# A change to a kernel

A Trainium2 kernel in raw Bass. Each change is traced through the code before it is run; then its result is given, and at the end why.

## The inputs

From the reference program:

~~~python
kernel_name = 'mk_gnn_preln_d1_gnn_r64_586c95'
~~~

The reference program's inputs, by name, type and shape:

~~~text
x: float32 [100000, 160]
src: int32 [25000]
dst: int32 [25000]
edge_attr_3: float32 [25000, 3]
edge_attr_64: float32 [25000, 64]
L0_gnn_W_skip0: float32 [64, 96]
L0_gnn_W_skip1: float32 [32, 32]
L0_gnn_W_nl0: float32 [64, 64]
L0_gnn_W_nl1: float32 [32, 32]
L0_gnn_W_fc1: float32 [64, 64]
L0_gnn_W_fc2: float32 [64, 224]
L0_gnn_W_out_s: float32 [96, 96]
L0_gnn_W_out_v: float32 [128, 32]
~~~

## The kernel

This version passes the check below. Parts that the changes do not touch are left out, as marked.

~~~python
from contextlib import ExitStack
import concourse.bass as bass
from concourse import mybir
ALU = mybir.AluOpType
ACT = mybir.ActivationFunctionType
F32 = mybir.dt.float32
F16 = mybir.dt.float16
BF16 = mybir.dt.bfloat16
I32 = mybir.dt.int32
AX_X = mybir.AxisListType.X
P = 128
EPS = 1e-5
def gnn_layer(nc, x, src, dst, edge_vec, edge_feat_t, w_skip0, w_skip1, w_nl0, w_nl1,
              w_fc1, w_fc2, w_out_s, w_out_v, out):
    N, F = x.shape
    S = w_skip0.shape[0]
    V = w_skip1.shape[0]
    SG = w_skip0.shape[1]
    W = w_fc2.shape[1]
    Z = SG + 3 * V
    assert (S, V, F, SG, W) == (64, 32, 160, 96, 224)
    ET, NT = src.shape
    GE = 4
    NG = NT // GE
    EF = w_fc1.shape[0]
    assert NT % GE == 0 and NT % 8 == 0
    G = 8
    MN = P * G
    NM = -(-N // MN)
    LAST_P = (N - (NM - 1) * MN) // G
    assert N % G == 0
    BPM = G // 2
    NB = NM * BPM
    CAP = P
    MW = 200
    LOCAL, NODE = Z, Z + 1
    TP = 2 * P + 3 * V
    CORE = GE * 64
    TS = 256
    messages = nc.dram_tensor("messages", (1 + ET * NT, MW), F32).ap()
    with ExitStack() as ctx:
        def sb(name, shape, dt=F32):
            return ctx.enter_context(nc.sbuf_tensor(name, shape, dt))
        def sem(name):
            return ctx.enter_context(nc.semaphore(name))
# ... lines 46 to 51 left out
        iota_slot = sb("iota_slot", [P, CAP], F16)
# ... lines 53 to 64 left out
        row_no = sb("row_no", [ET, 1])
        vec = sb("vec", [ET, NT, 3])
        vec_sq = sb("vec_sq", [ET, NT, 3])
        vec_d2 = sb("vec_d2", [ET, NT])
        vec_r = sb("vec_r", [ET, NT])
        half_nt = sb("half_nt", [ET, NT])
        hat = sb("hat", [ET, NT, 4])
        slots_i = sb("slots_i", [CAP, NB], I32)
        tab_row = sb("tab_row", [CAP, NB])
# ... lines 74 to 81 left out
        wo_a = sb("wo_a", [P, V + SG])
        wo_b = sb("wo_b", [P, SG + 3 * V])
        wo_c = sb("wo_c", [3 * V, 3 * V])
        BR = 8
        bin_hot = sb("bin_hot", [ET, BR, NB], BF16)
        rank_junk = sb("rank_junk", [ET, 2, NB], BF16)
        rank = sb("rank", [ET, BR])
        off_slot = sb("off_slot", [ET, GE, CAP])
        slot_t = sb("slot_t", [ET, GE, CAP], BF16)
        slot_r = sb("slot_r", [ET, GE, CAP], BF16)
        D = 4
        msg = sb("msg", [ET, 2, GE, V + MW])
        hu = sb("hu", [ET, GE, 3, V])
        zeros_w = sb("zeros_w", [ET, P])
        row0 = sb("row0", [1, MW])
        with ExitStack() as msg_ctx:
            def sb_msg(name, shape, dt=F32):
                return msg_ctx.enter_context(nc.sbuf_tensor(name, shape, dt))
            dst_g = sb_msg("dst_g", [ET, D, GE], I32)
# ... lines 101 to 118 left out
        RC = 10
        NC = NT // RC
        CREDIT = 2 * RC
        again = sb("again", [ET, 2, RC, MW])
        rel = sb("rel", [ET, 2, RC])
        macro_base = sb("macro_base", [ET, 1])
        iota_key = sb("iota_key", [ET, MN])
        key_hot = sb("key_hot", [ET, 2, MN])
        U = 4
        RP = 1
        xb = sb("xb", [P, U, G, F])
        n_stat = sb("n_stat", [P, U, G, 6])
        n_sum = sb("n_sum", [P, U, 5, G])
        n_rstd = sb("n_rstd", [P, U, G])
        n_bias = sb("n_bias", [P, U, G])
        nn = sb("nn", [P, 2, 2, F, 4])
        slot_m = sb("slot_m", [P, U, BPM], I32)
        mg = sb("mg", [P, U, BPM, MW])
        hot = sb("hot", [P, 2, BPM, 2 * P])
# ... lines 138 to 142 left out
        s_w = sem("s_w")
        s_clr = sem("s_clr")
        s_const = sem("s_const")
        s_pc = sem("s_pc")
        s_dc = sem("s_dc")
        s_tab = sem("s_tab")
        s_r = sem("s_r")
        s_wready = sem("s_wready")
        s_row0 = sem("s_row0")
        s_held = sem("s_held")
        b_hot = sem("b_hot")
        b_pre = sem("b_pre")
        b_rank = sem("b_rank")
        b_off = sem("b_off")
        b_slot = sem("b_slot")
        b_row = sem("b_row")
        b_const = sem("b_const")
        b_tab = sem("b_tab")
# ... lines 161 to 207 left out
                self.mul = sem(f"{name}_mul")
                self.res = [sem(f"{name}_res{h}") for h in range(2)]
                self.st = [sem(f"{name}_st{u}") for u in range(U)]
        main = Nodes("n")
        redo = Nodes("r")
        r_iota = sem("r_iota")
        r_key = sem("r_key")
# ... lines 215 to 218 left out
        weight_loads = [(wfc2[0:EF, :], w_fc2), (wfc2[EF:2 * EF, :], w_fc2)]
# ... lines 220 to 236 left out
        def wait(eng, s, value):
            if not (isinstance(value, int) and value <= 0):
                eng.wait_ge(s, value)
        def earlier(q, b, depth, per):
            return q // depth * per if isinstance(q, int) else (q - b) * (per // depth)
        def edge_tiles(eng, body):
            def round_b(q):
                for k in range(BR):
                    body(q * BR + k, k)
            round_b(0)
            with eng.Fori(1, NT // BR - 1) as q:
                round_b(q)
            round_b(NT // BR - 1)
        def tile_exists(t):
            return not isinstance(t, int) or 0 <= t < NT
        def groups(eng, body):
            loops = (NG - 3 - D) // D
            for q in range(D):
                body(q, q % D)
            with eng.Fori(0, loops) as r:
                for b in range(D):
                    body(D * r + (D + b), b)
            for q in range(D * (loops + 1), NG + 3):
                body(q, q % D)
        def within(q):
            return not isinstance(q, int) or 0 <= q < NG
        def chunks(eng, body):
            with eng.Fori(0, NC // 2) as r:
                body(2 * r, 0)
                body(2 * r + 1, 1)
        def macros(eng, body):
            full = (NM - 4 - U) // U
            for i in range(U):
                body(i, i % U)
            with eng.Fori(0, full) as r:
                for u in range(U):
                    body(U * r + (U + u), u)
            for i in range(U + U * full, NM):
                body(i, i % U)
        def macro_exists(i):
            return not isinstance(i, int) or 0 <= i < NM
        with ExitStack() as psum_ctx:
            def ps(name, shape, dt=F32):
                return psum_ctx.enter_context(nc.psum_tensor(name, shape, dt))
# ... lines 281 to 298 left out
            def _(sp):
# ... lines 300 to 303 left out
                for to, of in weight_loads:
                    sp.dma_start(to, of).then_inc(s_w, 16)
                sp.dma_start(messages[0:1, :], row0[:, :]).then_inc(s_row0, 16)
                def store_msgs(p, b):
                    sp.wait_ge(e_fix, p + 1)
                    rows = messages[bass.ds(p * (GE * ET) + 1, GE * ET), :]
                    sp.dma_start(rows.rearrange("(t p) c -> p t c", p=ET), msg[:, b, :, V:V + MW]).then_inc(e_st[b], 16)
                def load_f(q, c):
                    wait(sp, e_h1, q - 1)
                    sp.dma_start(ef[:, c, :], edge_feat_t[bass.ds(q * (2 * EF), 2 * EF), :]).then_inc(e_f[c], 16)
                load_f(0, 0)
                def round_e(q, b):
                    if within(q + 1):
                        load_f(q + 1, 1 - b % 2)
                    if within(q - 3):
                        store_msgs(q - 3, 1 - b % 2)
                groups(sp, round_e)
                def nodes(n, every):
                    def load_x(i, u):
                        rows = x[bass.ds(i * MN, MN), :].rearrange("(p g) f -> p g f", g=G)
                        sp.dma_start(xb[:, u, :, :], rows).then_inc(n.x[u], 16)
                    def load_last(u):
                        rows = x[(NM - 1) * MN:N, :].rearrange("(p g) f -> p g f", g=G)
                        sp.dma_start(xb[0:LAST_P, u, :, :], rows).then_inc(n.x[u], 16)
                    def store_o(i, u):
                        sp.wait_ge(n.res[0], i + 1)
                        sp.wait_ge(n.res[1], i + 1)
                        if isinstance(i, int) and i == NM - 1:
                            rows = out[(NM - 1) * MN:N, :].rearrange("(p g) f -> p g f", g=G)
                            sp.dma_start(rows, ob[0:LAST_P, u, :, :]).then_inc(n.st[u], 16)
                        else:
                            rows = out[bass.ds(i * MN, MN), :].rearrange("(p g) f -> p g f", g=G)
                            sp.dma_start(rows, ob[:, u, :, :]).then_inc(n.st[u], 16)
                    load_x(0, 0)
                    load_x(1, 1)
                    load_x(2, 2)
                    def round_n(i, u):
                        if macro_exists(i - 1):
                            store_o(i - 1, (u + 3) % U)
                        if isinstance(i, int) and i + 3 == NM - 1:
                            load_last((u + 3) % U)
                        elif macro_exists(i + 3):
                            load_x(i + 3, (u + 3) % U)
                        if every:
                            def chunk(k, b):
                                sp.wait_ge(r_used, RC * (i * NC + k - 1) + CREDIT)
                                rows = messages[bass.ds(k * (RC * ET) + 1, RC * ET), :]
                                sp.dma_start(again[:, b, :, :], rows.rearrange("(t p) c -> p t c", p=ET)
                                             ).then_inc(r_m[b], 16)
                            chunks(sp, chunk)
                    macros(sp, round_n)
                    store_o(NM - 1, (NM - 1) % U)
                    for u in range(U):
                        sp.wait_ge(n.st[u], 16 * len(range(u, NM, U)))
                nodes(main, False)
                sp.wait_ge(b_fin, 1)
                with sp.If(sp.value_load(most_i[0:1, 0:1]) > CAP):
                    nodes(redo, True)
            @block.gpsimd
            def _(pool):
                pool.memset(neg_half[:], -0.5).then_inc(s_const, 1)
                pool.memset(half_nt[:], -0.5).then_inc(s_const, 1)
                pool.memset(ident[:], 0.0).then_inc(s_pc, 1)
                pool.memset(tri_before[:], 0.0).then_inc(s_pc, 1)
                pool.memset(tri_rest[:], 0.0).then_inc(s_pc, 1)
                pool.iota(iota_i[:], pattern=[[1, 512]], base=0, channel_multiplier=0).then_inc(s_const, 1)
                pool.iota(row_i[:], pattern=[[1, 1]], base=1, channel_multiplier=1).then_inc(s_const, 1)
                pool.wait_ge(s_pc, 3)
                pool.affine_select(out=ident[:], in_=ident[:], compare_op=ALU.not_equal, fill=1.0, base=0,
                                   pattern=[[-1, P]], channel_multiplier=1).then_inc(s_const, 1)
                pool.affine_select(out=tri_before[:], in_=tri_before[:], compare_op=ALU.is_ge, fill=1.0, base=0,
                                   pattern=[[-1, ET]], channel_multiplier=1).then_inc(s_const, 1)
                pool.affine_select(out=tri_rest[:], in_=tri_rest[:], compare_op=ALU.is_gt, fill=1.0, base=0,
                                   pattern=[[1, ET]], channel_multiplier=-1).then_inc(s_const, 1)
                def tile_b(t, k):
                    wait(pool, b_tab, t - GE + 1)
                    pool.wait_ge(b_rank, t + 1)
                    pool.sem_inc(s_held, 1)
                    pool.tensor_scalar(slot_r[:, k % GE, :], iota_slot[0:ET, :], rank[:, k:k + 1], row_no[:, 0:1],
                                       ALU.is_equal, ALU.mult).then_inc(b_row, 1)
                pool.wait_ge(b_const, 1)
                edge_tiles(pool, tile_b)
                pool.wait_ge(s_tab, 1)
                pool.tensor_tensor(vec_r[:], vec_d2[:], half_nt[:], ALU.pow).then_inc(s_r, 1)
                def gathers(q, b):
                    wait(pool, e_norm, q - D + 1)
                    pool.tensor_copy(dst_g[:, b, :], dst_i[:, bass.ds(q * GE, GE)]).then_inc(e_idx, 1)
                    pool.wait_ge(e_idx, q + 1)
                    pool.sem_inc(s_held, 1)
                    for t in range(GE):
                        pool.indirect_dma_start(xg[:, b, t, :], None, x[:, :],
                                                bass.IndirectOffsetOnAxis(ap=dst_g[:, b, t:t + 1], axis=0)
                                                ).then_inc(e_x[b], 16)
                def scales(q, b):
                    pool.wait_ge(e_var, q + 1)
                    pool.tensor_tensor(e_rstd[:, b, :], e_sum[:, b, 4, :], neg_half[0:ET, 0:GE], ALU.pow).then_inc(e_pw, 1)
                    pool.wait_ge(e_pw, q + 1)
                    pool.tensor_tensor(e_bias[:, b, :], e_sum[:, b, 2, :], e_rstd[:, b, :], ALU.mult).then_inc(e_ln, 1)
                pool.wait_ge(s_in, 48)
                for q in range(3):
                    gathers(q, q)
                scales(0, 0)
                scales(1, 1)
                def round_e(q, b):
                    if within(q + 3):
                        gathers(q + 3, (b + 3) % D)
                    if within(q + 2):
                        scales(q + 2, (b + 2) % D)
                    if within(q - 1):
                        p = q - 1
                        h = hat[:, bass.ds(p * GE, GE), :]
                        pool.wait_ge(e_t1, p + 1)
                        wait(pool, e_tp, p)
                        pool.tensor_tensor(cr_a[:, :, 0:2, :], w4xv[:, :, 1:3, :],
                                           h[:, :, 2:4].unsqueeze(3).to_broadcast((ET, GE, 2, V)), ALU.mult)
                        pool.tensor_tensor(cr_a[:, :, 2, :], w4xv[:, :, 0, :],
                                           h[:, :, 1:2].to_broadcast((ET, GE, V)), ALU.mult).then_inc(e_gp, 1)
                groups(pool, round_e)
                def nodes(n, every):
                    def fetch(i, u):
                        wait(pool, n.z, 2 * (i - U) + 2)
                        pool.tensor_copy(slot_m[:, u, :], slots_i[:, bass.ds(i * BPM, BPM)]).then_inc(n.idx, 1)
                        pool.wait_ge(n.idx, i + 1)
                        pool.sem_inc(s_held, 1)
                        for k in range(BPM):
                            pool.indirect_dma_start(mg[:, u, k, :], None, messages[:, :],
                                                    bass.IndirectOffsetOnAxis(ap=slot_m[:, u, k:k + 1], axis=0)
                                                    ).then_inc(n.g[u], 16)
                    def ln_n(i, u):
                        pool.wait_ge(n.var, i + 1)
                        pool.tensor_tensor(n_rstd[:, u, :], n_sum[:, u, 4, :], neg_half[:, :], ALU.pow).then_inc(n.pw, 1)
                        pool.wait_ge(n.pw, i + 1)
                        pool.tensor_tensor(n_bias[:, u, :], n_sum[:, u, 2, :], n_rstd[:, u, :], ALU.mult).then_inc(n.ln, 1)
                    if not every:
                        fetch(0, 0)
                        fetch(1, 1)
                    ln_n(0, 0)
                    ln_n(1, 1)
                    def residual(i, u):
                        pool.wait_ge(n.mul, 2 * i + 1)
                        pool.tensor_tensor(ob[:, u, 0:RP, :], ob[:, u, 0:RP, :], xb[:, u, 0:RP, :], ALU.add).then_inc(n.res[0], 1)
                    def round_n(i, u):
                        if macro_exists(i - 1):
                            residual(i - 1, (u + 3) % U)
                        if macro_exists(i + 2):
                            if not every:
                                fetch(i + 2, (u + 2) % U)
                            ln_n(i + 2, (u + 2) % U)
                    macros(pool, round_n)
                    residual(NM - 1, (NM - 1) % U)
                pool.wait_ge(b_fin, 1)
                pool.wait_ge(s_row0, 16)
                pool.wait_ge(e_st[0], 16 * (NG // 2))
                pool.wait_ge(e_st[1], 16 * (NG // 2))
                nodes(main, False)
                pool.wait_ge(b_fin, 1)
                with pool.If(pool.value_load(most_i[0:1, 0:1]) > CAP):
                    pool.iota(iota_i[:], pattern=[[1, 4], [G, P]], base=0, channel_multiplier=0).then_inc(r_iota, 1)
                    nodes(redo, True)
            @block.vector
            def _(dve):
                steps = [0]
                def link(ins):
                    steps[0] += 1
                    ins.then_inc(s_dc, 1)
                    dve.wait_ge(s_dc, steps[0])
# ... lines 470 to 473 left out
                dve.memset(ones_bf[:], 1.0)
                dve.memset(zeros_bf[:], 0.0).then_inc(s_clr, 1)
                dve.wait_ge(s_in, 48)
                dve.wait_ge(s_const, 7)
                link(dve.tensor_tensor(vec_sq[:], vec[:], vec[:], ALU.mult))
                link(dve.tensor_tensor(vec_d2[:], vec_sq[:, :, 0], vec_sq[:, :, 1], ALU.add))
                dve.tensor_tensor(vec_d2[:], vec_d2[:], vec_sq[:, :, 2], ALU.add).then_inc(s_tab, 1)
                dve.tensor_copy(iota_bin[:], iota_i[:, 0:NB])
                dve.tensor_copy(iota_slot[:], iota_i[:, 0:CAP])
# ... lines 483 to 494 left out
                def bins_of(t, k):
                    wait(dve, b_tab, t - BR + 1)
                    dve.tensor_scalar(bin_hot[:, k, :], iota_bin[0:ET, :], bin_of[:, bass.ds(t, 1)], None,
                                      ALU.is_equal).then_inc(b_hot, 1)
                for t in range(4):
                    bins_of(t, t)
                def tile_b(t, k):
                    wait(dve, b_rank, t - 1)
                    dve.wait_ge(b_pre, t + 1)
                    dve.tensor_tensor_reduce(out=rank_junk[:, k % 2, :], in0=bin_hot[:, k, :], in1=p_cnt[k % 2], scale=1.0,
                                             scalar=0.0, op0=ALU.mult, op1=ALU.add,
                                             accum_out=rank[:, k:k + 1]).then_inc(b_rank, 1)
                    if tile_exists(t + 4):
                        bins_of(t + 4, (k + 4) % BR)
                edge_tiles(dve, tile_b)
                dve.wait_ge(b_end, 1)
                dve.reduce_max(most[:], p_cnt[(NT - 1) % 2], AX_X).then_inc(b_most, 1)
                dve.wait_ge(b_most, 1)
                dve.tensor_copy(most_i[:], most[:])
                dve.wait_ge(b_lo, 1)
                dve.scalar_tensor_tensor(out=slots_i[:], in0=p_tile, scalar=float(ET), in1=tab_row[:],
                                         op0=ALU.mult, op1=ALU.add).then_inc(b_fin, 1)
                dve.wait_ge(s_r, 1)
                link(dve.tensor_tensor(hat[:, :, 0:3], vec[:], vec_r[:, :].unsqueeze(2).to_broadcast((ET, NT, 3)), ALU.mult))
                dve.tensor_copy(hat[:, :, 3], hat[:, :, 0]).then_inc(s_tab, 1)
                dve.wait_ge(s_tab, 2)
                dve.wait_ge(s_w, 16 * len(weight_loads))
                dve.tensor_scalar(wo_a[0:S, :], wo_a[0:S, :], 1.0 / 32.0, None, ALU.mult)
                dve.tensor_scalar(wo_a[S:2 * S, :], wo_a[S:2 * S, :], 3.0 ** 0.5 / 32.0, None, ALU.mult)
                dve.tensor_scalar(wo_b[:], wo_b[:], 1.0 / 32.0, None, ALU.mult)
                dve.tensor_scalar(wo_c[:], wo_c[:], 1.5 ** 0.5 / 32.0, None, ALU.mult).then_inc(s_wready, 1)
                def layer_norm(rows, stat, sums, chain, base, done, meanwhile=(None, None)):
                    for t in range(rows.shape[1]):
                        last = dve.bn_stats(stat[:, t, :], rows[:, t, :])
                    last.then_inc(chain, 1)
                    dve.wait_ge(chain, base + 1)
                    dve.tensor_tensor(sums[:, 0, :], stat[:, :, 1], stat[:, :, 4], ALU.subtract)
                    dve.tensor_tensor(sums[:, 1, :], stat[:, :, 2], stat[:, :, 5], ALU.add)
                    dve.tensor_tensor(sums[:, 2, :], stat[:, :, 1], stat[:, :, 4], ALU.add).then_inc(chain, 1)
                    if meanwhile[0]:
                        meanwhile[0]()
                    dve.wait_ge(chain, base + 2)
                    dve.tensor_tensor(sums[:, 3, :], sums[:, 0, :], sums[:, 0, :], ALU.mult)
                    dve.tensor_scalar(sums[:, 1, :], sums[:, 1, :], 1.0 / F, EPS, ALU.mult, ALU.add)
                    dve.tensor_scalar(sums[:, 2, :], sums[:, 2, :], -0.5, None, ALU.mult).then_inc(chain, 1)
                    if meanwhile[1]:
                        meanwhile[1]()
                    dve.wait_ge(chain, base + 3)
                    dve.scalar_tensor_tensor(out=sums[:, 4, :], in0=sums[:, 3, :], scalar=0.25,
                                             in1=sums[:, 1, :], op0=ALU.mult, op1=ALU.add).then_inc(done, 1)
                def stats_e(q, b):
                    dve.wait_ge(e_x[b], earlier(q, b, D, 64) + 64)
                    wait(dve, e_norm, q - D + 1)
                    layer_norm(xg[:, b, :, :], e_stat[:, b, :, :], e_sum[:, b, :, :], e_c, 3 * q, e_var)
# ... lines 549 to 581 left out
                def complete(p, c):
                    h3 = hat[:, bass.ds(p * GE, GE), 0:3].unsqueeze(3).to_broadcast((ET, GE, 3, V))
                    v = msg[:, c, :, V + SG:V + Z].rearrange("p t (i k) -> p t i k", i=3)
                    dve.wait_ge(e_msb, 2 * p + 2)
                    wait(dve, e_fix, p)
                    dve.tensor_tensor(hu[:], msg[:, c, :, 0:V].unsqueeze(2).to_broadcast((ET, GE, 3, V)), h3,
                                      ALU.mult).then_inc(e_c4, 1)
                    dve.tensor_copy(msg[:, c, :, V + LOCAL:V + NODE + 1], place_of[:, bass.ds(p * GE, GE), :])
                    dve.wait_ge(e_c4, p + 1)
                    dve.tensor_tensor(v, v, hu[:], ALU.add).then_inc(e_fix, 1)
                stats_e(0, 0)
                stats_e(1, 1)
                def round_e(q, b):
                    if within(q + 2):
                        stats_e(q + 2, (b + 2) % D)
                    if within(q - 3):
                        complete(q - 3, (b + 1) % 2)
                    if within(q - 1):
                        products(q - 1, (b + 1) % 2)
                groups(dve, round_e)
                def nodes(n, every):
                    def stats_n(i, u, meanwhile=(None, None)):
                        dve.wait_ge(n.x[u], earlier(i, u, U, 16) + 16)
                        wait(dve, n.norm, 2 * (i - U) + 2)
                        layer_norm(xb[:, u, :, :], n_stat[:, u, :, :], n_sum[:, u, :, :], n.c, 3 * i, n.var,
                                   meanwhile)
                    def hot_n(i, u, bins=range(BPM)):
                        if 0 in bins:
                            dve.wait_ge(n.g[u], earlier(i, u, U, 64) + 64)
                            wait(dve, n.z, 2 * (i - 2) + 2)
                        for k in bins:
                            last = dve.tensor_scalar(hot[:, u % 2, k, :], iota_local[:], mg[:, u, k, LOCAL:LOCAL + 1],
                                                     None, ALU.is_equal)
                        if BPM - 1 in bins:
                            last.then_inc(n.hot, 1)
                    def gate(i, u, h):
                        if h == 0:
                            wait(dve, n.st[u], earlier(i, u, U, 16))
                        dve.wait_ge(n.sg, 2 * i + h + 1)
                        z = q_z[h]
                        o = ob[:, u, 4 * h:4 * h + 4, :]
                        dve.tensor_tensor(o[:, :, 0:S], z[:, :, 0:S], sg[:, h, :, 0:S], ALU.mult)
                        dve.tensor_tensor(o[:, :, S:F].rearrange("p t (i k) -> p t i k", i=3),
                                          z[:, :, SG:Z].rearrange("p t (i k) -> p t i k", i=3),
                                          sg[:, h, :, S:SG].unsqueeze(2).to_broadcast((P, 4, 3, V)),
                                          ALU.mult).then_inc(n.mul, 1)
                    def residual(i, u):
                        dve.wait_ge(n.mul, 2 * i + 2)
                        dve.tensor_tensor(ob[:, u, RP:G, :], ob[:, u, RP:G, :], xb[:, u, RP:G, :], ALU.add).then_inc(n.res[1], 1)
                    def places(i):
                        def chunk(k, b):
# ... lines 633 to 638 left out
                            for t in range(RC):
                                m = c * RC + t
                                dve.wait_ge(r_used, m - 1 + CREDIT)
                                dve.tensor_scalar(key_hot[:, t % 2, :], iota_key[:], rel[:, b, t:t + 1], None,
                                                  ALU.is_equal).then_inc(n.hot, 1)
                        chunks(dve, chunk)
                        dve.tensor_scalar(macro_base[:], macro_base[:], float(MN), None, ALU.add).then_inc(r_base, 1)
                        dve.wait_ge(r_base, i + 1)
                    stats_n(0, 0)
                    stats_n(1, 1)
                    if not every:
                        hot_n(0, 0)
                    def round_n(i, u):
                        if macro_exists(i - 1):
                            gate(i - 1, (u + 3) % U, 1)
                            residual(i - 1, (u + 3) % U)
                        if macro_exists(i + 1) and not every:
                            hots = [lambda b=b: hot_n(i + 1, (u + 1) % U, b) for b in (range(0, 2), range(2, 4))]
                        else:
                            hots = [None, None]
                        if macro_exists(i + 2):
                            stats_n(i + 2, (u + 2) % U, hots)
                        else:
                            for h in hots:
                                if h:
                                    h()
                        if every:
                            places(i)
                        gate(i, u, 0)
                    macros(dve, round_n)
                    gate(NM - 1, (NM - 1) % U, 1)
                    residual(NM - 1, (NM - 1) % U)
                nodes(main, False)
                dve.wait_ge(b_fin, 1)
                with dve.If(dve.value_load(most_i[0:1, 0:1]) > CAP):
                    dve.wait_ge(r_iota, 1)
# ... lines 675 to 678 left out
                    nodes(redo, True)
            @block.scalar
            def _(act):
                act.wait_ge(b_const, 1)
                def slots_of(t, k):
                    act.activation(slot_t[:, k % GE, :], off_slot[:, k % GE, :], ACT.Relu,
                                   bias=tile_no[:, bass.ds(t, 1)], scale=neg_tile[:, bass.ds(t, 1)]).then_inc(b_slot, 1)
                def tile_b(t, k):
                    wait(act, b_tab, t - GE + 1)
                    wait(act, b_off, t)
                    act.wait_ge(b_rank, t + 1)
                    act.activation(off_slot[:, k % GE, :], iota_slot[0:ET, :], ACT.Abs, bias=rank[:, k:k + 1],
                                   scale=-1.0).then_inc(b_off, 1)
                    if tile_exists(t - 1):
                        slots_of(t - 1, (k - 1) % BR)
                edge_tiles(act, tile_b)
                act.wait_ge(b_off, NT)
                slots_of(NT - 1, (NT - 1) % BR)
                act.wait_ge(b_end, 1)
                act.activation(tab_row[:], p_row, ACT.Copy).then_inc(b_lo, 1)
                def norm_e(q, b, tiles):
                    act.wait_ge(e_ln, q + 1)
                    wait(act, e_t, q - 1)
                    for t in tiles:
                        last = act.activation(hn[:, b % 2, :, t], xg[:, b, t, :], ACT.Relu,
                                              bias=e_bias[:, b, t:t + 1], scale=e_rstd[:, b, t:t + 1])
                    if GE - 1 in tiles:
                        last.then_inc(e_norm, 1)
                norm_e(0, 0, range(GE))
                def round_e(q, b):
                    c = b % 2
                    def take(t):
                        p = q - 2
                        if within(p):
                            act.wait_ge(e_tt, GE * p + t + 1)
                            wait(act, e_m, GE * p + t - 1)
                            act.activation(tpt[:, t % 2, :], p_tt, ACT.Copy).then_inc(e_ttsb, 1)
                    def put(p, c, j):
                        if within(p):
                            act.wait_ge(e_m, GE * p + 2 * j + 2)
                            if j == 0:
                                wait(act, e_st[c], earlier(p, c, 2, 16))
                            act.activation(msg[:, c, 2 * j:2 * j + 2, 0:V + Z], p_m, ACT.Copy).then_inc(e_msb, 1)
                    if within(q):
                        act.wait_ge(e_t, q + 1)
                        wait(act, e_xs, q - 1)
                        act.activation(ht[:, c, :], p_t, ACT.Copy)
                        act.activation(hz[:, c, :], p_tz, ACT.Copy).then_inc(e_ht, 1)
                    put(q - 3, 1 - c, 1)
                    take(0)
                    if within(q):
                        act.wait_ge(e_h1, q + 1)
                        wait(act, e_w, q)
                        act.activation(hid[:], p_h, ACT.Relu).then_inc(e_hid, 1)
                    take(1)
                    if within(q + 1):
                        norm_e(q + 1, (b + 1) % D, range(0, 2))
                    take(2)
                    put(q - 2, c, 0)
                    if within(q + 1):
                        norm_e(q + 1, (b + 1) % D, range(2, 4))
                    take(3)
                    if within(q):
                        act.wait_ge(e_w, q + 1)
                        wait(act, e_tp, q - 1)
                        act.activation(w_sb[:, c, :, :], p_w, ACT.Copy).then_inc(e_wsb, 1)
                groups(act, round_e)
                def nodes(n, every):
                    def norm(i, u, h):
                        act.wait_ge(n.ln, i + 1)
                        wait(act, n.t, 2 * (i - 2) + h + 1)
                        for g in range(4 * h, 4 * h + 4):
                            last = act.activation(nn[:, u % 2, h, :, g % 4], xb[:, u, g, :], ACT.Relu,
                                                  bias=n_bias[:, u, g:g + 1], scale=n_rstd[:, u, g:g + 1])
                        last.then_inc(n.norm, 1)
                    def evacuate(i, h):
                        act.wait_ge(n.t, 2 * i + h + 1)
                        wait(act, n.z, 2 * i + h - 1)
                        act.activation(nt_a[:, h, :], q_t[h], ACT.Copy)
                        act.activation(nt_z[:, h, :], q_tz[h], ACT.Copy).then_inc(n.ht, 1)
                    def sigmoids(i, h):
                        act.wait_ge(n.z, 2 * i + h + 1)
                        wait(act, n.mul, 2 * i + h - 1)
                        act.activation(sg[:, h, :, :], q_z[h][:, :, 0:SG], ACT.Sigmoid).then_inc(n.sg, 1)
                    norm(0, 0, 0)
                    norm(0, 0, 1)
                    evacuate(0, 0)
                    def round_n(i, u):
                        if macro_exists(i - 1):
                            sigmoids(i - 1, 1)
                        evacuate(i, 1)
                        if macro_exists(i + 1):
                            norm(i + 1, (u + 1) % U, 0)
                        sigmoids(i, 0)
                        if macro_exists(i + 1):
                            evacuate(i + 1, 0)
                            norm(i + 1, (u + 1) % U, 1)
                    macros(act, round_n)
                    sigmoids(NM - 1, 1)
                nodes(main, False)
                act.wait_ge(b_fin, 1)
                with act.If(act.value_load(most_i[0:1, 0:1]) > CAP):
                    nodes(redo, True)
# ... lines 782 to 787 left out
                def count(k, tri, of):
                    return pe.matmul(p_cnt[k % 2], tri[:], bin_hot[:, of % BR, :], start=False, stop=False,
                                     skip_group_check=True)
                def table(t, k):
                    pe.wait_ge(b_slot, t + 1)
                    pe.wait_ge(b_row, t + 1)
                    for o, slot in ((p_tile, slot_t), (p_row, slot_r)):
                        last = pe.matmul(o, slot[:, k % GE, :], bin_hot[:, k, :], start=False, stop=False,
                                         skip_group_check=True)
                    last.then_inc(b_tab, 1)
# ... lines 798 to 801 left out
                def tile_b(t, k):
                    if tile_exists(t + 2):
                        pe.wait_ge(b_hot, t + 3)
                    pe.wait_ge(b_rank, t + 1)
                    count(k, tri_rest, k)
                    if tile_exists(t + 2):
                        count(k, ones_bf, k + 1)
                        count(k, tri_before, k + 2).then_inc(b_pre, 1)
                    if tile_exists(t - 2):
                        table(t - 2, (k - 2) % BR)
# ... lines 812 to 894 left out
                def nodes(n, every):
                    def turn(i, u, h):
                        pe.wait_ge(n.norm, 2 * i + h + 1)
                        wait(pe, n.ht, 2 * i + h - 1)
                        for t in range(4):
                            pe.transpose(q_t[h][:, t * P:(t + 1) * P], nn[:, u % 2, h, 0:P, t], ident[:])
                        pe.transpose(q_tz[h], nn[:, u % 2, h, P:F, :], ident[:]).then_inc(n.t, 1)
                    def skip(i, h):
                        z = q_z[h]
                        pe.wait_ge(n.ht, 2 * i + h + 1)
                        wait(pe, n.mul, 2 * i + h - 1)
                        for t in range(4):
                            pe.matmul(z[:, t, 0:F], nt_a[:, h, t * P:(t + 1) * P], wsk_a[:], start=(t % 2 == 0),
                                      stop=False, skip_group_check=True)
                        for j in range(2):
                            last = pe.matmul(z[:, 2 * j:2 * j + 2, F:Z], nt_z[:, h, :],
                                             wsk_z[:, 2 * V * j:2 * V * j + 2 * V],
                                             start=False, stop=every, skip_group_check=True)
                        return last
                    def add(i, u, h):
                        if h == 0:
                            pe.wait_ge(n.hot, i + 1)
                        for t in range(4):
                            g = 4 * h + t
                            last = pe.matmul(q_z[h][:, t, 0:Z], hot[:, u % 2, g // 2, (g % 2) * P:(g % 2) * P + P],
                                             mg[:, u, g // 2, 0:Z], start=False, stop=True, skip_group_check=True)
                        last.then_inc(n.z, 1)
                    def add_every(i):
                        def chunk(k, b):
                            for t in range(RC):
                                pe.wait_ge(n.hot, (i * NC + k) * RC + t + 1)
                                for g in range(G):
                                    last = pe.matmul(q_z[g // 4][:, g % 4, 0:Z], key_hot[:, t % 2, g * P:g * P + P],
                                                     again[:, b, t, 0:Z], start=False, stop=True, skip_group_check=True)
                                last.then_inc(r_used, 1)
                        chunks(pe, chunk)
                        for h in range(2):
                            pe.matmul(q_z[h][:, 0, 0:Z], zeros_w[:], again[:, 0, 0, 0:Z], start=False, stop=True,
                                      skip_group_check=True).then_inc(n.z, 1)
                    turn(0, 0, 0)
                    def round_n(i, u):
                        turn(i, u, 1)
                        skip(i, 0)
                        if not every:
                            add(i, u, 0)
                        if macro_exists(i + 1):
                            turn(i + 1, (u + 1) % U, 0)
                        skip(i, 1)
                        if every:
                            add_every(i)
                        else:
                            add(i, u, 1)
                    macros(pe, round_n)
# ... lines 948 to 952 left out
_WEIGHTS = ["W_skip0", "W_skip1", "W_nl0", "W_nl1", "W_fc1", "W_fc2", "W_out_s", "W_out_v"]
def _swap(a, rows, cols):
    import numpy as _np
    n = a.shape[0]
    v = a[:, 64:].reshape(n, rows, cols).transpose(0, 2, 1).reshape(n, rows * cols)
    return _np.ascontiguousarray(_np.concatenate([a[:, :64], v], axis=1))
# ... lines 959 to 973 left out
def kernel(**inputs):
# ... lines 975 to 979 left out
    args = [nc.dram_tensor(n, a.shape, _mybir.dt.from_np(a.dtype), kind="ExternalInput").ap()
            for n, a in arrays.items()]
    out = nc.dram_tensor("out_0_dram", arrays["x"].shape, _mybir.dt.float32, kind="ExternalOutput").ap()
# ... lines 983 to 986 left out
~~~

## The check

Each version is built for the chip and then run in the instruction-level simulator with its race detector on. The run must end, and the outputs must be finite and agree with the reference within bounds. A version can fail by a data race, a semaphore race, a deadlock, NaN or inf, wrong values, a read of memory that it has not written, or a refusal by the build. The simulator fills memory that was never written with NaN and refuses most reads of bytes that still belong to an earlier tile. The race detector takes semaphore waits and drains, with what follows from them, as order. Queue order serves between TensorE's matmuls and transposes, except in the row-tile case below; on another engine it does not order a compute instruction's write after an earlier compute instruction's read, whatever the distance. It also counts as data races, when nothing orders them, two engines on one PSUM bank and 32-partition quadrant, reads included; two matmuls from different row tiles of one tiling mode into one bank and quadrant; and two Pool instructions in which different Q7 cores both read or both write the same 16 partitions, the cores being counted from each operand's start partition. A wait on an engine's compute instruction covers its earlier compute instructions. Most reads of SBUF or PSUM bytes last written under another tensor's name are refused, padding included.

## Change 1, to the kernel above

~~~diff
--- before.py
+++ after.py
@@ -67,7 +67,7 @@
         vec_sq = sb("vec_sq", [ET, NT, 3])
         vec_d2 = sb("vec_d2", [ET, NT])
         vec_r = sb("vec_r", [ET, NT])
-        half_nt = sb("half_nt", [ET, NT])
+        vec_n = sb("vec_n", [ET, 2, NT])
         hat = sb("hat", [ET, NT, 4])
         slots_i = sb("slots_i", [CAP, NB], I32)
         tab_row = sb("tab_row", [CAP, NB])
@@ -208,6 +208,7 @@
                 self.mul = sem(f"{name}_mul")
                 self.res = [sem(f"{name}_res{h}") for h in range(2)]
                 self.st = [sem(f"{name}_st{u}") for u in range(U)]
+        OPEN, ROUNDS = "open", "rounds"
         main = Nodes("n")
         redo = Nodes("r")
         r_iota = sem("r_iota")
@@ -317,8 +318,7 @@
                         load_f(q + 1, 1 - b % 2)
                     if within(q - 3):
                         store_msgs(q - 3, 1 - b % 2)
-                groups(sp, round_e)
-                def nodes(n, every):
+                def nodes(n, every, parts=(OPEN, ROUNDS)):
                     def load_x(i, u):
                         rows = x[bass.ds(i * MN, MN), :].rearrange("(p g) f -> p g f", g=G)
                         sp.dma_start(xb[:, u, :, :], rows).then_inc(n.x[u], 16)
@@ -334,9 +334,12 @@
                         else:
                             rows = out[bass.ds(i * MN, MN), :].rearrange("(p g) f -> p g f", g=G)
                             sp.dma_start(rows, ob[:, u, :, :]).then_inc(n.st[u], 16)
-                    load_x(0, 0)
-                    load_x(1, 1)
-                    load_x(2, 2)
+                    if OPEN in parts:
+                        load_x(0, 0)
+                        load_x(1, 1)
+                        load_x(2, 2)
+                    if ROUNDS not in parts:
+                        return
                     def round_n(i, u):
                         if macro_exists(i - 1):
                             store_o(i - 1, (u + 3) % U)
@@ -355,14 +358,15 @@
                     store_o(NM - 1, (NM - 1) % U)
                     for u in range(U):
                         sp.wait_ge(n.st[u], 16 * len(range(u, NM, U)))
-                nodes(main, False)
+                nodes(main, False, (OPEN,))
+                groups(sp, round_e)
+                nodes(main, False, (ROUNDS,))
                 sp.wait_ge(b_fin, 1)
                 with sp.If(sp.value_load(most_i[0:1, 0:1]) > CAP):
                     nodes(redo, True)
             @block.gpsimd
             def _(pool):
                 pool.memset(neg_half[:], -0.5).then_inc(s_const, 1)
-                pool.memset(half_nt[:], -0.5).then_inc(s_const, 1)
                 pool.memset(ident[:], 0.0).then_inc(s_pc, 1)
                 pool.memset(tri_before[:], 0.0).then_inc(s_pc, 1)
                 pool.memset(tri_rest[:], 0.0).then_inc(s_pc, 1)
@@ -375,16 +379,6 @@
                                    pattern=[[-1, ET]], channel_multiplier=1).then_inc(s_const, 1)
                 pool.affine_select(out=tri_rest[:], in_=tri_rest[:], compare_op=ALU.is_gt, fill=1.0, base=0,
                                    pattern=[[1, ET]], channel_multiplier=-1).then_inc(s_const, 1)
-                def tile_b(t, k):
-                    wait(pool, b_tab, t - GE + 1)
-                    pool.wait_ge(b_rank, t + 1)
-                    pool.sem_inc(s_held, 1)
-                    pool.tensor_scalar(slot_r[:, k % GE, :], iota_slot[0:ET, :], rank[:, k:k + 1], row_no[:, 0:1],
-                                       ALU.is_equal, ALU.mult).then_inc(b_row, 1)
-                pool.wait_ge(b_const, 1)
-                edge_tiles(pool, tile_b)
-                pool.wait_ge(s_tab, 1)
-                pool.tensor_tensor(vec_r[:], vec_d2[:], half_nt[:], ALU.pow).then_inc(s_r, 1)
                 def gathers(q, b):
                     wait(pool, e_norm, q - D + 1)
                     pool.tensor_copy(dst_g[:, b, :], dst_i[:, bass.ds(q * GE, GE)]).then_inc(e_idx, 1)
@@ -402,8 +396,14 @@
                 pool.wait_ge(s_in, 48)
                 for q in range(3):
                     gathers(q, q)
-                scales(0, 0)
-                scales(1, 1)
+                def tile_b(t, k):
+                    wait(pool, b_tab, t - GE + 1)
+                    pool.wait_ge(b_rank, t + 1)
+                    pool.sem_inc(s_held, 1)
+                    pool.tensor_scalar(slot_r[:, k % GE, :], iota_slot[0:ET, :], rank[:, k:k + 1], row_no[:, 0:1],
+                                       ALU.is_equal, ALU.mult).then_inc(b_row, 1)
+                pool.wait_ge(b_const, 1)
+                edge_tiles(pool, tile_b)
                 def round_e(q, b):
                     if within(q + 3):
                         gathers(q + 3, (b + 3) % D)
@@ -418,8 +418,7 @@
                                            h[:, :, 2:4].unsqueeze(3).to_broadcast((ET, GE, 2, V)), ALU.mult)
                         pool.tensor_tensor(cr_a[:, :, 2, :], w4xv[:, :, 0, :],
                                            h[:, :, 1:2].to_broadcast((ET, GE, V)), ALU.mult).then_inc(e_gp, 1)
-                groups(pool, round_e)
-                def nodes(n, every):
+                def nodes(n, every, parts=(OPEN, ROUNDS)):
                     def fetch(i, u):
                         wait(pool, n.z, 2 * (i - U) + 2)
                         pool.tensor_copy(slot_m[:, u, :], slots_i[:, bass.ds(i * BPM, BPM)]).then_inc(n.idx, 1)
@@ -434,11 +433,14 @@
                         pool.tensor_tensor(n_rstd[:, u, :], n_sum[:, u, 4, :], neg_half[:, :], ALU.pow).then_inc(n.pw, 1)
                         pool.wait_ge(n.pw, i + 1)
                         pool.tensor_tensor(n_bias[:, u, :], n_sum[:, u, 2, :], n_rstd[:, u, :], ALU.mult).then_inc(n.ln, 1)
+                    if OPEN in parts:
+                        ln_n(0, 0)
+                        ln_n(1, 1)
+                    if ROUNDS not in parts:
+                        return
                     if not every:
                         fetch(0, 0)
                         fetch(1, 1)
-                    ln_n(0, 0)
-                    ln_n(1, 1)
                     def residual(i, u):
                         pool.wait_ge(n.mul, 2 * i + 1)
                         pool.tensor_tensor(ob[:, u, 0:RP, :], ob[:, u, 0:RP, :], xb[:, u, 0:RP, :], ALU.add).then_inc(n.res[0], 1)
@@ -451,11 +453,15 @@
                             ln_n(i + 2, (u + 2) % U)
                     macros(pool, round_n)
                     residual(NM - 1, (NM - 1) % U)
+                scales(0, 0)
+                scales(1, 1)
+                nodes(main, False, (OPEN,))
+                groups(pool, round_e)
                 pool.wait_ge(b_fin, 1)
                 pool.wait_ge(s_row0, 16)
                 pool.wait_ge(e_st[0], 16 * (NG // 2))
                 pool.wait_ge(e_st[1], 16 * (NG // 2))
-                nodes(main, False)
+                nodes(main, False, (ROUNDS,))
                 pool.wait_ge(b_fin, 1)
                 with pool.If(pool.value_load(most_i[0:1, 0:1]) > CAP):
                     pool.iota(iota_i[:], pattern=[[1, 4], [G, P]], base=0, channel_multiplier=0).then_inc(r_iota, 1)
@@ -474,7 +480,7 @@
                 dve.memset(ones_bf[:], 1.0)
                 dve.memset(zeros_bf[:], 0.0).then_inc(s_clr, 1)
                 dve.wait_ge(s_in, 48)
-                dve.wait_ge(s_const, 7)
+                dve.wait_ge(s_const, 6)
                 link(dve.tensor_tensor(vec_sq[:], vec[:], vec[:], ALU.mult))
                 link(dve.tensor_tensor(vec_d2[:], vec_sq[:, :, 0], vec_sq[:, :, 1], ALU.add))
                 dve.tensor_tensor(vec_d2[:], vec_d2[:], vec_sq[:, :, 2], ALU.add).then_inc(s_tab, 1)
@@ -514,15 +520,6 @@
                 dve.wait_ge(b_lo, 1)
                 dve.scalar_tensor_tensor(out=slots_i[:], in0=p_tile, scalar=float(ET), in1=tab_row[:],
                                          op0=ALU.mult, op1=ALU.add).then_inc(b_fin, 1)
-                dve.wait_ge(s_r, 1)
-                link(dve.tensor_tensor(hat[:, :, 0:3], vec[:], vec_r[:, :].unsqueeze(2).to_broadcast((ET, NT, 3)), ALU.mult))
-                dve.tensor_copy(hat[:, :, 3], hat[:, :, 0]).then_inc(s_tab, 1)
-                dve.wait_ge(s_tab, 2)
-                dve.wait_ge(s_w, 16 * len(weight_loads))
-                dve.tensor_scalar(wo_a[0:S, :], wo_a[0:S, :], 1.0 / 32.0, None, ALU.mult)
-                dve.tensor_scalar(wo_a[S:2 * S, :], wo_a[S:2 * S, :], 3.0 ** 0.5 / 32.0, None, ALU.mult)
-                dve.tensor_scalar(wo_b[:], wo_b[:], 1.0 / 32.0, None, ALU.mult)
-                dve.tensor_scalar(wo_c[:], wo_c[:], 1.5 ** 0.5 / 32.0, None, ALU.mult).then_inc(s_wready, 1)
                 def layer_norm(rows, stat, sums, chain, base, done, meanwhile=(None, None)):
                     for t in range(rows.shape[1]):
                         last = dve.bn_stats(stat[:, t, :], rows[:, t, :])
@@ -589,8 +586,6 @@
                     dve.tensor_copy(msg[:, c, :, V + LOCAL:V + NODE + 1], place_of[:, bass.ds(p * GE, GE), :])
                     dve.wait_ge(e_c4, p + 1)
                     dve.tensor_tensor(v, v, hu[:], ALU.add).then_inc(e_fix, 1)
-                stats_e(0, 0)
-                stats_e(1, 1)
                 def round_e(q, b):
                     if within(q + 2):
                         stats_e(q + 2, (b + 2) % D)
@@ -598,8 +593,7 @@
                         complete(q - 3, (b + 1) % 2)
                     if within(q - 1):
                         products(q - 1, (b + 1) % 2)
-                groups(dve, round_e)
-                def nodes(n, every):
+                def nodes(n, every, parts=(OPEN, ROUNDS)):
                     def stats_n(i, u, meanwhile=(None, None)):
                         dve.wait_ge(n.x[u], earlier(i, u, U, 16) + 16)
                         wait(dve, n.norm, 2 * (i - U) + 2)
@@ -644,8 +638,11 @@
                         chunks(dve, chunk)
                         dve.tensor_scalar(macro_base[:], macro_base[:], float(MN), None, ALU.add).then_inc(r_base, 1)
                         dve.wait_ge(r_base, i + 1)
-                    stats_n(0, 0)
-                    stats_n(1, 1)
+                    if OPEN in parts:
+                        stats_n(0, 0)
+                        stats_n(1, 1)
+                    if ROUNDS not in parts:
+                        return
                     if not every:
                         hot_n(0, 0)
                     def round_n(i, u):
@@ -668,7 +665,25 @@
                     macros(dve, round_n)
                     gate(NM - 1, (NM - 1) % U, 1)
                     residual(NM - 1, (NM - 1) % U)
-                nodes(main, False)
+                stats_e(0, 0)
+                stats_e(1, 1)
+                dve.wait_ge(s_r, 1)
+                link(dve.reciprocal(vec_r[:], vec_r[:]))
+                link(dve.tensor_tensor(vec_n[:, 0, :], vec_r[:], vec_r[:], ALU.mult))
+                link(dve.tensor_tensor(vec_n[:, 1, :], vec_n[:, 0, :], vec_d2[:], ALU.mult))
+                link(dve.tensor_scalar(vec_n[:, 0, :], vec_n[:, 1, :], -0.5, 1.5, ALU.mult, ALU.add))
+                link(dve.tensor_tensor(vec_r[:], vec_r[:], vec_n[:, 0, :], ALU.mult))
+                link(dve.tensor_tensor(hat[:, :, 0:3], vec[:], vec_r[:, :].unsqueeze(2).to_broadcast((ET, NT, 3)), ALU.mult))
+                dve.tensor_copy(hat[:, :, 3], hat[:, :, 0]).then_inc(s_tab, 1)
+                dve.wait_ge(s_tab, 2)
+                dve.wait_ge(s_w, 16 * len(weight_loads))
+                dve.tensor_scalar(wo_a[0:S, :], wo_a[0:S, :], 1.0 / 32.0, None, ALU.mult)
+                dve.tensor_scalar(wo_a[S:2 * S, :], wo_a[S:2 * S, :], 3.0 ** 0.5 / 32.0, None, ALU.mult)
+                dve.tensor_scalar(wo_b[:], wo_b[:], 1.0 / 32.0, None, ALU.mult)
+                dve.tensor_scalar(wo_c[:], wo_c[:], 1.5 ** 0.5 / 32.0, None, ALU.mult).then_inc(s_wready, 1)
+                nodes(main, False, (OPEN,))
+                groups(dve, round_e)
+                nodes(main, False, (ROUNDS,))
                 dve.wait_ge(b_fin, 1)
                 with dve.If(dve.value_load(most_i[0:1, 0:1]) > CAP):
                     dve.wait_ge(r_iota, 1)
@@ -679,6 +694,8 @@
                     nodes(redo, True)
             @block.scalar
             def _(act):
+                act.wait_ge(s_tab, 1)
+                act.activation(vec_r[:], vec_d2[:], ACT.Sqrt).then_inc(s_r, 1)
                 act.wait_ge(b_const, 1)
                 def slots_of(t, k):
                     act.activation(slot_t[:, k % GE, :], off_slot[:, k % GE, :], ACT.Relu,
@@ -704,7 +721,6 @@
                                               bias=e_bias[:, b, t:t + 1], scale=e_rstd[:, b, t:t + 1])
                     if GE - 1 in tiles:
                         last.then_inc(e_norm, 1)
-                norm_e(0, 0, range(GE))
                 def round_e(q, b):
                     c = b % 2
                     def take(t):
@@ -742,8 +758,7 @@
                         act.wait_ge(e_w, q + 1)
                         wait(act, e_tp, q - 1)
                         act.activation(w_sb[:, c, :, :], p_w, ACT.Copy).then_inc(e_wsb, 1)
-                groups(act, round_e)
-                def nodes(n, every):
+                def nodes(n, every, parts=(OPEN, ROUNDS)):
                     def norm(i, u, h):
                         act.wait_ge(n.ln, i + 1)
                         wait(act, n.t, 2 * (i - 2) + h + 1)
@@ -760,8 +775,11 @@
                         act.wait_ge(n.z, 2 * i + h + 1)
                         wait(act, n.mul, 2 * i + h - 1)
                         act.activation(sg[:, h, :, :], q_z[h][:, :, 0:SG], ACT.Sigmoid).then_inc(n.sg, 1)
-                    norm(0, 0, 0)
-                    norm(0, 0, 1)
+                    if OPEN in parts:
+                        norm(0, 0, 0)
+                        norm(0, 0, 1)
+                    if ROUNDS not in parts:
+                        return
                     evacuate(0, 0)
                     def round_n(i, u):
                         if macro_exists(i - 1):
@@ -775,7 +793,10 @@
                             norm(i + 1, (u + 1) % U, 1)
                     macros(act, round_n)
                     sigmoids(NM - 1, 1)
-                nodes(main, False)
+                norm_e(0, 0, range(GE))
+                nodes(main, False, (OPEN,))
+                groups(act, round_e)
+                nodes(main, False, (ROUNDS,))
                 act.wait_ge(b_fin, 1)
                 with act.If(act.value_load(most_i[0:1, 0:1]) > CAP):
                     nodes(redo, True)
~~~

### Trace

1. The hunks, in order.
 - `half_nt` becomes `vec_n [ET, 2, NT]`, and `OPEN`/`ROUNDS` are added.
 - SP: `nodes` is split. `load_x(0..2)` moves ahead of `groups(sp, round_e)` and touches `xb` slots 0 to 2 and `n.x[0..2]`.
 - Pool: the `half_nt` memset and the pow into `vec_r` go. `gathers(0..2)` moves ahead of `tile_b`. `ln_n(0)`, `ln_n(1)` run before `groups`, touching `n_rstd`, `n_bias`, `n.pw`, `n.ln`.
 - DVE: the `s_const` wait goes from 7 to 6. The `hat` and weight scaling moves after `stats_e(0)`, `stats_e(1)` and gains a reciprocal and a Newton step. `stats_n(0)`, `stats_n(1)` run before `groups`, touching `n_stat`, `n_sum`, `n.var`.
 - ACT: a Sqrt of `vec_d2` into `vec_r` comes first, raising `s_r`. `norm(0,0,0)`, `norm(0,0,1)` run before `groups`, writing `nn` slot 0.

2. Does `s_const` still reach its wait? Remaining increments are `neg_half`, two iotas and three `affine_select`s, which makes 6. The wait is 6, so it is met only when all have completed.

3. Is `vec_r` ordered and correct? DVE raises `s_tab` to 1 on its last write of `vec_d2`; ACT waits for 1, applies Sqrt, raises `s_r`; DVE waits `s_r` 1. Each following DVE operation up to the write of `hat[:, :, 0:3]` goes through `link`, which waits for its own completion on `s_dc`. The Trainium skill says a same-engine read after write is not safe without that wait. With y = 1/sqrt(d2), `vec_n[:,0]` is y², `vec_n[:,1]` is y²·d2, then 1.5 − 0.5·y²·d2 multiplies y. That is the Newton step for d2^(-1/2), which absorbs the loose Sqrt budget. Both `vec_n` halves are written before they are read.

4. Can the new head of ACT stall? `s_tab` 1 needs `s_in` 48, `s_const` 6 and two linked DVE operations. None of these printed producers waits on ACT. `b_const` comes afterwards, as before.

5. Does the new Pool order lock up? `gathers(0..2)` has `e_norm` thresholds −3, −2, −1, which `wait` skips, and uses `e_idx` 1, 2, 3. Then `edge_tiles` runs, with `b_rank` from DVE and `b_tab` from PE. `scales(0)` needs `e_var` 1 from `stats_e(0)`, whose gathers are already issued. DVE then needs `s_r`, and ACT supplied that first. `ln_n(0)` needs `n.var` 1 from `stats_n(0)`, which needs `n.x[0]` 16 from SP's unconditional load. ACT's `norm_e(0)` needs `e_ln` 1, and `norm(0,0,*)` needs `n.ln` 1. The chain has no cycle.

6. Do counts survive the split? `n.x` gets one load each for 0, 1, 2 in OPEN, and `round_n(0)` continues at macro 3. `n.var` and `n.ln` reach 2 in OPEN, and `round_n(0)` asks for macro 2. `n.norm` reaches 2, and `round_n(0)` on ACT writes macro 1. `layer_norm` uses base `3*i` on `n.c`, still 0 and 3. Redo runs both parts; its Pool skips `fetch`, so its sequence is unchanged.

7. Who owns the bytes of `xb` while `groups` runs? `dst_g = sb_msg(...)` is allocated under `with ExitStack() as msg_ctx:`. The next visible line after the omitted block, `RC = 10`, stands at the outer indentation, so that context has closed and its SBUF is free again. Only then come `again`, `rel`, `macro_base`, `iota_key`, `key_hot`, `xb`, `n_stat`, `nn`. `msg`, whose stores can be in flight late, was kept outside `msg_ctx`. The layout therefore reads as node buffers reusing edge-stage bytes.

8. Does `xb` lie beyond the reused part? With ET = 125, bytes per partition ahead of `xb` are `again` 2·10·200·4 = 16000, `rel` 80, `macro_base` 4, `iota_key` 4096, `key_hot` 8192: total 28372. Slots 0 to 2 of `xb` then cover about 28372 to 43732, each slot being 8·160·4 = 5120.

9. How large is the edge region? Most of its declarations are in the omitted lines 101 to 118, so sizes come from printed uses. `dst_g` is 64. `xg[:, b, t, :]` with D = 4, GE = 4, F = 160 is 10240. `e_stat` 384, `e_sum` 320, `e_rstd` and `e_bias` 128 make 832. `hn[:, b%2, :, t]` is 5120. `w_sb[:, c, :, :]` with GE·224 is 7168. `ht`, shaped like four 125-column transposes in two slots, is 4000, and `hz` 1000. The sum is 28424, already above 28372, before `ef`, `hid`, `w4xv`, `cr_a` (1536), `tpt` (about 2816) and the products. A region near 40 KB is likely, so some edge buffers share bytes with `xb` slots 0 to 2. Exact placement is not printed.

10. What ordered these two uses before? SP first ran `groups`, whose last `store_msgs(NG-1)` does `sp.wait_ge(e_fix, p + 1)` with value NG. Only then was `load_x(0, 0)` issued, so DVE had completed the last message and, through it, its producers. The change removes that position: `nodes(main, False, (OPEN,))` issues three loads with no wait at all.

11. What orders them now? Slot 0 is at least read by `stats_n(0)` and `norm(0,0,*)` before ACT enters `groups`. The slot 2 load's own semaphore, `n.x[2]`, is waited for only in `stats_n(2)`, inside ROUNDS after all edge groups. Edge writes (`w_sb`, `tpt`, `cr_a` and the like) have no wait on `n.x[2]`. No printed wait orders a DMA write into `xb` slot 2 and such a write to the same bytes. Slot 1 is little better: ACT waits only for `n.ln` 1.

12. Would values survive anyway? Edge groups would overwrite slots 0 to 2 before `stats_n(2)` and the residual adds read them, and those reads would meet bytes last written under another name. That consequence comes later than those writes.

13. Other places. `hat` is still written before `products`, which follows it on DVE behind `s_tab` 2; `wo_*` scaling still precedes `s_wready`. `vec_n` adds NT·4 bytes per partition over `half_nt`, and the SBUF total cannot be formed.

14. Weighing. Synchronisation of the new arithmetic and the semaphore order hold. The early `xb` loads into bytes that the closed `msg_ctx` very probably shares with live edge buffers do not. The forecast is a data race first, with foreign-name reads behind it; the remaining doubt is the unprinted allocation block.

Verdict before the run: it fails with a data race (chance of passing: 27 in 100).

### Result

The version read memory that it had not written, or went out of bounds.

~~~text
RuntimeError: Attempt to read data for sbuf tensor xb (id: 79) accessed memory that's potentially conflicting with
  - tp (line 99, 
~~~

## Trying a fix

Steps 7 to 12 found it: `xb` (id 79) shares bytes with `tp`, whose line 99 is `sb_msg`'s return; the rest is cut. Every buffer OPEN touches needs bytes outside `msg_ctx`. With `n.norm` early, a wait on `e_msb` also keeps `turn` behind ACT's last `p_m` read.

~~~diff
--- before.py
+++ after.py
@@ -95,4 +95,11 @@
         zeros_w = sb("zeros_w", [ET, P])
         row0 = sb("row0", [1, MW])
+        U = 4
+        xb = sb("xb", [P, U, G, F])
+        n_stat = sb("n_stat", [P, U, G, 6])
+        n_sum = sb("n_sum", [P, U, 5, G])
+        n_rstd = sb("n_rstd", [P, U, G])
+        n_bias = sb("n_bias", [P, U, G])
+        nn = sb("nn", [P, 2, 2, F, 4])
         with ExitStack() as msg_ctx:
             def sb_msg(name, shape, dt=F32):
@@ -125,12 +132,5 @@
         iota_key = sb("iota_key", [ET, MN])
         key_hot = sb("key_hot", [ET, 2, MN])
-        U = 4
         RP = 1
-        xb = sb("xb", [P, U, G, F])
-        n_stat = sb("n_stat", [P, U, G, 6])
-        n_sum = sb("n_sum", [P, U, 5, G])
-        n_rstd = sb("n_rstd", [P, U, G])
-        n_bias = sb("n_bias", [P, U, G])
-        nn = sb("nn", [P, 2, 2, F, 4])
         slot_m = sb("slot_m", [P, U, BPM], I32)
         mg = sb("mg", [P, U, BPM, MW])
@@ -953,4 +953,5 @@
                             pe.matmul(q_z[h][:, 0, 0:Z], zeros_w[:], again[:, 0, 0, 0:Z], start=False, stop=True,
                                       skip_group_check=True).then_inc(n.z, 1)
+                    pe.wait_ge(e_msb, 2 * NG)
                     turn(0, 0, 0)
                     def round_n(i, u):
~~~

The six buffers that OPEN writes no longer share bytes with `tp` or its neighbours. They take 32384 bytes per partition during the edge stage; the node-stage total is unchanged, and the edge region probably fits under it. `e_msb` reaches exactly 2·NG from ACT's two `put`s per group, so the new wait can be met and orders `turn` after the last `p_m` read. The unprinted allocations and PSUM views leave the main doubt. Chance of passing: 80 in 100.

The patched version passed the check.

The run confirms that allocating the six buffers OPEN writes before `msg_ctx` opens cures the refused read; the early work stays. The patched version was not run on a chip. The `e_msb` wait guesses at left-out PSUM lines and was not tested alone.

## Why change 1 failed

The rule, from the check: most reads of bytes last written under another tensor's name are refused. Before the change, the last `store_msgs` in `groups(sp, round_e)` held `load_x(0, 0)` back until the edge stage had finished with those bytes.

A chip would be harmed too (not run): by the message both tensors share bytes, and with the moved loads both are in use at once, so normalisation or residuals would take edge data.

The trace in hindsight. Steps 7 to 12 reached the cause. Step 14 went wrong in ranking "a data race first, with foreign-name reads behind it", resting on step 11.

In step 11, "Slot 1 is little better" looks at ACT alone. In OPEN, `stats_n(0)` and `stats_n(1)` wait for `n.x[0]` and `n.x[1]` before DVE enters `groups`, so DVE's writes inside `groups` follow those two loads; Pool gets the same for both through `n.var`, and ACT gets it for slot 0 through `n.ln`. No race was reported.

The refused read needs no unlucky timing, because the overwritten values are read again in ROUNDS, ordered or not. Step 12 stated this and then called it later.

Step 9's sum of 28424 recounts, though it assumes that every listed buffer lies in `msg_ctx`; `tp` was left out of it, and "about 2816" for `tpt` is a guess.

Step 6 counts `n.norm` to 2 but does not ask what its late arrival had ordered. Whether the first two `turn` calls needed it rests on lines left out; the patched version waits for `e_msb` before them.

To carry over. When work moves ahead of a stage, check whether its buffers were allocated after that stage's context closed. If so, ask whether values written early are read again after the stage has reused the bytes, because no wait saves them while that reuse still falls between the early write and the later read.
